# A change to a kernel

A Trainium2 kernel in Tile for eight cores. Each change is traced through the code before it is run; then its result is given, and at the end why.

## The inputs

From the reference program:

~~~python
kernel_name = 'mk_adj_preln_d1_adj_r2_890202'
_drawn_inputs = setup_float32
def setup_float32(seed: int=0):
    np.random.seed(seed)
    _w = jnp.asarray
    def _rec_inputs():
        import jax
        import jax.numpy as jnp
        _gk = jax.random.key(0)
        x = -0.0005207 + 1.001 * jax.random.normal(jax.random.fold_in(_gk, 1), (8192, 128), jnp.float32)
        _a = jax.random.bernoulli(jax.random.fold_in(_gk, 2), 0.000976562, (8192, 8192))
        _a = jnp.logical_or(_a, jnp.swapaxes(_a, -1, -2))
        _a = jnp.logical_or(_a, jnp.eye(8192, dtype=bool))
        _af = _a.astype(jnp.float32)
        _af = _af * jax.random.uniform(jax.random.fold_in(_gk, 3), (8192, 8192), jnp.float32, 0.05, 1)
        adj = _af
        return (x, adj)
    x, adj = _rec_inputs()
    def _L0_gnn_setup():
        import jax, jax.numpy as jnp
        import numpy as np
        N = 8192
        IN_DIM = 128
        OUT_DIM = 128
        def _message(X, A, W):
            deg = jnp.sum(A, axis=1, keepdims=True)
            A_norm = A / jnp.where(deg > 0, deg, 1.0)
            return A_norm @ X @ W
        key = jax.random.key(0)
        k1, k2, k3, k4 = jax.random.split(key, 4)
        X = jax.random.normal(k1, (N, IN_DIM), dtype=jnp.float32)
        A = jax.random.uniform(k2, (N, N), dtype=jnp.float32)
        W_in = jax.random.normal(k3, (IN_DIM, OUT_DIM), dtype=jnp.float32) / np.sqrt(IN_DIM)
        W_out = jax.random.normal(k4, (IN_DIM, OUT_DIM), dtype=jnp.float32) / np.sqrt(IN_DIM)
        return {'X': X, 'A': A, 'W_in': W_in, 'W_out': W_out}
    _L0_gnn_all = _L0_gnn_setup()
    _L0_gnn_in = {k: v for k, v in _L0_gnn_all.items() if k in ('W_in', 'W_out')}
    del _L0_gnn_all
    return {'x': x, 'adj': adj, 'L0_gnn_W_in': _L0_gnn_in['W_in'], 'L0_gnn_W_out': _L0_gnn_in['W_out']}
def setup_float32(seed=0):
    import zlib
    import numpy as np
    out = dict(_drawn_inputs(seed))
    spreads = {}
    factors = {}
    for name, (base, spread) in spreads.items():
        noise = np.random.default_rng([zlib.crc32(name.encode()), seed]).standard_normal(out[name].shape)
        drawn = base * np.exp(spread * noise) if base else spread * noise
        out[name] = jnp.asarray(drawn.astype(out[name].dtype))
    for name, factor in factors.items():
        out[name] = (out[name] * factor).astype(out[name].dtype)
    return out
def setup_inputs():
    return {k: jnp.asarray(v).astype(jnp.bfloat16) for k, v in setup_float32(0).items()}
~~~

## The kernel

This version passes the check below.

~~~python
import concourse.bass as bass
import concourse.tile as tile
from concourse import mybir
from concourse.masks import make_identity
from contextlib import ExitStack
FP32 = mybir.dt.float32
BF16 = mybir.dt.bfloat16
U32 = mybir.dt.uint32
ALU = mybir.AluOpType
ACTF = mybir.ActivationFunctionType
GROUPS = [list(range(8))]
EPS = 1e-5
W = 130
ZW = 260
RING = 6
def input_shard_spec():
    return {}
def kernel(tc, ins, outs):
    nc = tc.nc
    x, adj = ins["x"], ins["adj"]
    w_in, w_out = ins["L0_gnn_W_in"], ins["L0_gnn_W_out"]
    out = outs[0]
    with ExitStack() as es:
        const = es.enter_context(tc.tile_pool(name="const", bufs=1))
        lpool = es.enter_context(tc.tile_pool(name="lpool", bufs=RING))
        tpool = es.enter_context(tc.tile_pool(name="tpool", bufs=2))
        zpool = es.enter_context(tc.tile_pool(name="zpool", bufs=2))
        ps = es.enter_context(
            tc.tile_pool(name="ps", bufs=1, space=bass.MemoryType.PSUM)
        )
        pid = nc.sync.partition_id()
        xs = const.tile([128, 4, 256], BF16, name="xs")
        xv = x[:, :].rearrange("(g k c q s) d -> c g q k (s d)", g=4, k=4, c=8, s=2)
        for g in range(4):
            nc.sync.dma_start(
                out=xs[32 * g : 32 * g + 32, :, :],
                in_=xv[bass.ds(pid, 1), g, :, :, :].rearrange("o q k e -> (o q) k e"),
            )
        wi = const.tile([128, 128], BF16, name="wi")
        wo = const.tile([128, 128], BF16, name="wo")
        nc.scalar.dma_start(out=wi[:], in_=w_in[:, :])
        nc.scalar.dma_start(out=wo[:], in_=w_out[:, :])
        av = adj[:, :].rearrange(
            "(a t c r s) (g k j) -> c t k g r s a j", a=4, t=4, c=8, s=2, g=4, k=4
        )
        lt = {}
        def load(kp, t2):
            t = lpool.tile([128, 2, 4, 512], BF16, name="lt")
            lt[kp, t2] = t
            for g in range(4):
                nc.sync.dma_start(
                    out=t[32 * g : 32 * g + 32, :, :, :],
                    in_=av[bass.ds(pid, 1), t2, kp, g, :, :, :, :].rearrange(
                        "o r s a j -> (o r) s a j"
                    ),
                )
        gran = [(kp, t2) for kp in range(4) for t2 in range(4)]
        for n in range(2):
            load(*gran[n])
        ident = const.tile([128, 128], BF16, name="ident")
        make_identity(nc, ident[:])
        sel = const.tile([128, 4, 4, 32], BF16, name="sel")
        for g in range(4):
            nc.gpsimd.tensor_copy(
                sel[:, :, g, :], ident[:].rearrange("p (a r) -> p a r", a=4)
            )
        gall = const.tile([128, 4, 8, 2 * W], BF16, name="gall")
        zrecv = [const.tile([128, 8, ZW], BF16, name=f"zrecv{k}") for k in range(4)]
        oall = const.tile([128, 4, 8, 256], BF16, name="oall")
        cc = es.enter_context(
            tc.collective(
                replica_groups=GROUPS,
                shared_outs=[gall[:], *[z[:] for z in zrecv], oall[:]],
                sems=12,
            )
        )
        st = const.tile([128, 8, 6], FP32, name="st")
        mv = const.tile([128, 8, 2], FP32, name="mv")
        rstd = const.tile([128, 8], FP32, name="rstd")
        epst = const.tile([128, 1], FP32, name="epst")
        nc.gpsimd.memset(epst[:], EPS)
        hn = const.tile([128, 8, 128], BF16, name="hn")
        hT = const.tile([128, 8, 128], BF16, name="hT")
        h4 = const.tile([128, 4, 8, 128], BF16, name="h4")
        gmine = const.tile([128, 4, 2, W], BF16, name="gmine")
        nc.gpsimd.memset(gmine[:, :, :, 128:130], 1.0)
        def norm(kp):
            ts = (2 * kp, 2 * kp + 1)
            for t in ts:
                nc.vector.bn_stats(st[:, t, :], xs[:, kp, 128 * (t % 2) : 128 * (t % 2) + 128])
            for t in ts:
                nc.vector.bn_aggr(mv[:, t, :], st[:, t, :])
            rs = rstd[:, 2 * kp : 2 * kp + 2]
            nc.scalar.activation(
                rs, mv[:, 2 * kp : 2 * kp + 2, 1], ACTF.Sqrt, bias=epst[:]
            )
            nc.vector.reciprocal(rs, rs)
            for t in ts:
                nc.vector.tensor_scalar(
                    hn[:, t, :],
                    xs[:, kp, 128 * (t % 2) : 128 * (t % 2) + 128],
                    mv[:, t, 0:1],
                    rstd[:, t : t + 1],
                    op0=ALU.subtract,
                    op1=ALU.mult,
                )
        def project(kp):
            pt = ps.tile([128, 2, 128], BF16, name="y0")
            for s in range(2):
                nc.tensor.transpose(pt[:, s, :], hn[:, 2 * kp + s, :], ident[:])
            nc.vector.tensor_scalar(
                hT[:, 2 * kp : 2 * kp + 2, :], pt[:], 0.0, None, op0=ALU.max
            )
            pg = ps.tile([128, 2, 128], FP32, name="y1")
            for s in range(2):
                nc.tensor.matmul(
                    pg[:, s, :], lhsT=hT[:, 2 * kp + s, :], rhs=wi[:], start=True, stop=True
                )
            nc.vector.tensor_copy(gmine[:, kp, :, 0:128], pg[:])
            inc = cc.remote_dma_broadcast_einops(
                gall[:, kp, :, :],
                gmine[:, kp, :, :].rearrange("p s w -> p (s w)"),
                remote_sem=cc.sems[kp],
                repeat="R p f -> S p R f",
            )
            cc.wait_inc(cc.sems[kp], inc, acquire=[gall[:, kp, :, :]])
        def spread(kp):
            for a2 in range(2):
                ph = ps.tile([128, 2, 256], FP32, name=("y2", "m")[a2])
                for aa in range(2):
                    nc.tensor.matmul(
                        ph[:, aa, :],
                        lhsT=sel[:, 2 * a2 + aa, :, :].rearrange("p g r -> p (g r)"),
                        rhs=hn[:, 2 * kp : 2 * kp + 2, :].rearrange("p t d -> p (t d)"),
                        start=True,
                        stop=True,
                    )
                dst = h4[:, 2 * a2 : 2 * a2 + 2, 2 * kp : 2 * kp + 2, :].rearrange(
                    "p a t d -> p a (t d)"
                )
                nc.scalar.activation(dst, ph[:], ACTF.Relu)
        norm(0)
        project(0)
        spread(0)
        for n in range(2, 16):
            load(*gran[n])
        for kp in range(1, 4):
            norm(kp)
            project(kp)
            spread(kp)
        zb = {}
        tt = {}
        zs = {}
        yb = [None] * 3
        junk_a = const.tile([128, 1024], BF16, name="junk_a")
        junk_v = const.tile([128, 512], BF16, name="junk_v")
        xo = const.tile([128, 8, 128], FP32, name="xo")
        omine = const.tile([128, 4, 256], BF16, name="omine")
        def do_z(kp, t2):
            if t2 == 0:
                zb[kp] = [ps.tile([128, 512], FP32, name=f"z{g}") for g in range(4)]
                zs[kp] = zpool.tile([128, 8, ZW], BF16, name="zs")
            for s in range(2):
                for a in range(4):
                    for g in range(4):
                        nc.tensor.matmul(
                            zb[kp][g][:],
                            lhsT=h4[32 * g : 32 * g + 32, a, 2 * t2 + s, :],
                            rhs=lt[kp, t2][32 * g : 32 * g + 32, s, a, :],
                            start=(t2 == 0 and s == 0 and a == 0),
                            stop=(t2 == 3 and s == 1 and a == 3),
                            tile_position=(32 * g, 0),
                        )
            if t2 == 3:
                for g in range(4):
                    dst = zs[kp][:, :, 64 * g : 64 * g + 64]
                    src = zb[kp][g][:].rearrange("p (c j) -> p c j", c=8)
                    if g % 2:
                        nc.scalar.copy(dst, src)
                    else:
                        nc.vector.tensor_copy(dst, src)
        def do_t(kp, t2):
            if t2 == 0:
                tt[kp] = tpool.tile([128, 8, 1024, 2], BF16, name="tt")
            src = (
                lt[kp, t2][:]
                .rearrange("p s a j -> p (s a j)")
                .bitcast(U32)
                .rearrange("p (a b c) -> p b a c", a=8, b=8)
            )
            dst = (
                tt[kp][:]
                .rearrange("p b i s -> p (b i s)")
                .bitcast(U32)
                .rearrange("p (b t a r) -> p t b a r", b=8, t=4, a=8)
            )
            for b in range(0, 8, 4):
                nc.vector.transpose(dst[:, t2, b : b + 4, :, :], src[:, b : b + 4, :, :])
        def do_c(kp):
            cs = zs[kp][:].rearrange("p c w -> p (c w)").bitcast(FP32)
            for b in range(8):
                for s in range(2):
                    acc = cs[:, 130 * b + 128 + s : 130 * b + 129 + s]
                    if (2 * b + s) % 4 == 3:
                        nc.vector.scalar_tensor_tensor(
                            junk_v[:],
                            tt[kp][:, b, 0:512, s],
                            1.0,
                            tt[kp][:, b, 512:1024, s],
                            op0=ALU.mult,
                            op1=ALU.add,
                            accum_out=acc,
                        )
                    else:
                        nc.scalar.activation(
                            junk_a[:], tt[kp][:, b, :, s], ACTF.Copy, accum_out=acc
                        )
        def send_z(kp):
            inc = cc.remote_dma_broadcast_einops(
                zrecv[kp][:],
                zs[kp][:],
                remote_sem=cc.sems[4 + kp],
                rearrange="R p S f -> S p R f",
            )
            cc.wait_inc(cc.sems[4 + kp], inc, acquire=[zrecv[kp][:]])
        def do_y(kp, t2):
            if yb[0] is None:
                for i in range(3):
                    yb[i] = ps.tile([128, 3, 129], FP32, name=f"y{i}")
            for i in (2 * t2, 2 * t2 + 1):
                for b in range(8):
                    for s in range(2):
                        nc.tensor.matmul(
                            yb[i // 3][:, i % 3, :],
                            lhsT=tt[kp][:, b, 128 * i : 128 * i + 128, s],
                            rhs=gall[:, kp, b, s * W : s * W + 129],
                            start=(kp == 0 and b == 0 and s == 0 and i % 3 == 0),
                            stop=(kp == 3 and b == 7 and s == 1),
                            skip_group_check=True,
                        )
        def guarded_reciprocal(dst, src, name):
            ok = const.tile([128, 2], FP32, name=name)
            nc.vector.tensor_scalar(ok[:], src, 0.0, None, op0=ALU.is_gt)
            nc.vector.tensor_mul(dst, src, ok[:])
            nc.vector.tensor_scalar(
                ok[:], ok[:], -1.0, 1.0, op0=ALU.mult, op1=ALU.add
            )
            nc.vector.tensor_add(dst, dst, ok[:])
            nc.vector.reciprocal(dst, dst)
        def do_xo(kp):
            cdeg = const.tile([128, 2], FP32, name=f"cdeg{kp}")
            rc = const.tile([128, 2], FP32, name=f"rc{kp}")
            cr = zrecv[kp][:].rearrange("p c w -> p (c w)").bitcast(FP32)
            cr = cr.rearrange("p (c w) -> p w c", c=8)
            nc.vector.tensor_reduce(
                cdeg[:], cr[:, 128:130, :], axis=mybir.AxisListType.X, op=ALU.add
            )
            guarded_reciprocal(rc[:], cdeg[:], f"okc{kp}")
            pz = ps.tile([128, 2, 128], FP32, name="m")
            for s in range(2):
                for c in range(8):
                    nc.tensor.matmul(
                        pz[:, s, :],
                        lhsT=zrecv[kp][:, c, 0:256].rearrange("p (m s) -> p s m", s=2)[
                            :, s, :
                        ],
                        rhs=wo[:],
                        start=(c == 0),
                        stop=(c == 7),
                    )
            for s in range(2):
                nc.vector.scalar_tensor_tensor(
                    xo[:, 2 * kp + s, :],
                    pz[:, s, :],
                    rc[:, s : s + 1],
                    xs[:, kp, 128 * s : 128 * s + 128],
                    op0=ALU.mult,
                    op1=ALU.add,
                )
        ov = out[:, :].rearrange("(g k c q s) d -> k g q c (s d)", g=4, k=4, c=8, s=2)
        def finish(kp):
            rdeg = const.tile([128, 2], FP32, name=f"rdeg{kp}")
            rr = const.tile([128, 2], FP32, name=f"rr{kp}")
            for s in range(2):
                i = 2 * kp + s
                nc.vector.tensor_copy(rdeg[:, s : s + 1], yb[i // 3][:, i % 3, 128:129])
            guarded_reciprocal(rr[:], rdeg[:], f"okr{kp}")
            for s in range(2):
                i = 2 * kp + s
                nc.vector.scalar_tensor_tensor(
                    omine[:, kp, 128 * s : 128 * s + 128],
                    yb[i // 3][:, i % 3, 0:128],
                    rr[:, s : s + 1],
                    xo[:, i, :],
                    op0=ALU.mult,
                    op1=ALU.add,
                )
            inc = cc.remote_dma_broadcast_einops(
                oall[:, kp, :, :],
                omine[:, kp, :],
                remote_sem=cc.sems[8 + kp],
                repeat="R p f -> S p R f",
            )
            cc.wait_inc(cc.sems[8 + kp], inc, acquire=[oall[:, kp, :, :]])
            for g in range(4):
                (nc.sync if g % 2 else nc.scalar).dma_start(
                    out=ov[kp, g, :, :, :], in_=oall[32 * g : 32 * g + 32, kp, :, :]
                )
        def pairs(kp, t2s):
            for t2 in t2s:
                do_z(kp, t2)
                do_t(kp, t2)
        pairs(0, (0, 1))
        do_y(0, 0)
        do_y(0, 1)
        pairs(0, (2, 3))
        do_c(0)
        send_z(0)
        do_y(0, 2)
        do_y(0, 3)
        pairs(1, (0, 1))
        do_y(1, 0)
        do_y(1, 1)
        pairs(1, (2, 3))
        do_c(1)
        send_z(1)
        do_xo(0)
        do_y(1, 2)
        do_y(1, 3)
        pairs(2, (0, 1, 2, 3))
        do_c(2)
        send_z(2)
        do_xo(1)
        do_y(2, 0)
        pairs(3, (0, 1, 2))
        do_y(2, 1)
        do_xo(2)
        pairs(3, (3,))
        do_c(3)
        send_z(3)
        do_y(3, 0)
        finish(0)
        do_y(3, 1)
        finish(1)
        do_y(2, 2)
        do_y(3, 2)
        finish(2)
        do_y(2, 3)
        do_xo(3)
        do_y(3, 3)
        finish(3)
~~~

## The check

Each version is built for the chip and then run in the instruction-level simulator with its race detector on. The run must end, and the outputs must be finite and agree with the reference within bounds. A version can fail by a data race, a semaphore race, a deadlock, NaN or inf, wrong values, a read of memory that it has not written, or a refusal by the build. The simulator fills memory that was never written with NaN and refuses most reads of bytes that still belong to an earlier tile. Tile gives a tile its slot at its first write; tiles of one tag take their slots in the order in which the code first writes them, while other ready work may be reordered; a deadlock over slots is found when the kernel is built.

## Change 1, to the kernel above

~~~diff
--- before.py
+++ after.py
@@ -67,11 +67,13 @@
         gall = const.tile([128, 4, 8, 2 * W], BF16, name="gall")
         zrecv = [const.tile([128, 8, ZW], BF16, name=f"zrecv{k}") for k in range(4)]
         oall = const.tile([128, 4, 8, 256], BF16, name="oall")
+        c3 = const.tile([128, 8, 2, 2], FP32, name="c3")
+        c3recv = const.tile([128, 8, 2, 2], FP32, name="c3recv")
         cc = es.enter_context(
             tc.collective(
                 replica_groups=GROUPS,
-                shared_outs=[gall[:], *[z[:] for z in zrecv], oall[:]],
-                sems=12,
+                shared_outs=[gall[:], *[z[:] for z in zrecv], oall[:], c3recv[:]],
+                sems=13,
             )
         )
         st = const.tile([128, 8, 6], FP32, name="st")
@@ -84,39 +86,58 @@
         h4 = const.tile([128, 4, 8, 128], BF16, name="h4")
         gmine = const.tile([128, 4, 2, W], BF16, name="gmine")
         nc.gpsimd.memset(gmine[:, :, :, 128:130], 1.0)
-        def norm(kp):
-            ts = (2 * kp, 2 * kp + 1)
-            for t in ts:
-                nc.vector.bn_stats(st[:, t, :], xs[:, kp, 128 * (t % 2) : 128 * (t % 2) + 128])
-            for t in ts:
+        def stats(kp):
+            for t in (2 * kp, 2 * kp + 1):
+                d0 = 128 * (t % 2)
+                nc.vector.bn_stats(st[:, t, :], xs[:, kp, d0 : d0 + 128])
+            for t in (2 * kp, 2 * kp + 1):
                 nc.vector.bn_aggr(mv[:, t, :], st[:, t, :])
-            rs = rstd[:, 2 * kp : 2 * kp + 2]
+        def root(t0, t1):
             nc.scalar.activation(
-                rs, mv[:, 2 * kp : 2 * kp + 2, 1], ACTF.Sqrt, bias=epst[:]
-            )
-            nc.vector.reciprocal(rs, rs)
-            for t in ts:
+                rstd[:, t0:t1], mv[:, t0:t1, 1], ACTF.Sqrt, bias=epst[:]
+            )
+        def recip(t0, t1):
+            nc.vector.reciprocal(rstd[:, t0:t1], rstd[:, t0:t1])
+        def scale(kp):
+            for t in (2 * kp, 2 * kp + 1):
+                d0 = 128 * (t % 2)
                 nc.vector.tensor_scalar(
                     hn[:, t, :],
-                    xs[:, kp, 128 * (t % 2) : 128 * (t % 2) + 128],
+                    xs[:, kp, d0 : d0 + 128],
                     mv[:, t, 0:1],
                     rstd[:, t : t + 1],
                     op0=ALU.subtract,
                     op1=ALU.mult,
                 )
+        def spread(kp, a2):
+            ph = ps.tile([128, 2, 256], FP32, name=("y2", "m")[a2])
+            for aa in range(2):
+                nc.tensor.matmul(
+                    ph[:, aa, :],
+                    lhsT=sel[:, 2 * a2 + aa, :, :].rearrange("p g r -> p (g r)"),
+                    rhs=hn[:, 2 * kp : 2 * kp + 2, :].rearrange("p t d -> p (t d)"),
+                    start=True,
+                    stop=True,
+                )
+            dst = h4[:, 2 * a2 : 2 * a2 + 2, 2 * kp : 2 * kp + 2, :].rearrange(
+                "p a t d -> p a (t d)"
+            )
+            return dst, ph
         def project(kp):
             pt = ps.tile([128, 2, 128], BF16, name="y0")
             for s in range(2):
                 nc.tensor.transpose(pt[:, s, :], hn[:, 2 * kp + s, :], ident[:])
-            nc.vector.tensor_scalar(
-                hT[:, 2 * kp : 2 * kp + 2, :], pt[:], 0.0, None, op0=ALU.max
-            )
+            d0, p0 = spread(kp, 0)
+            d1, p1 = spread(kp, 1)
+            nc.scalar.activation(hT[:, 2 * kp : 2 * kp + 2, :], pt[:], ACTF.Relu)
+            nc.vector.tensor_scalar(d1, p1[:], 0.0, None, op0=ALU.max)
             pg = ps.tile([128, 2, 128], FP32, name="y1")
             for s in range(2):
                 nc.tensor.matmul(
                     pg[:, s, :], lhsT=hT[:, 2 * kp + s, :], rhs=wi[:], start=True, stop=True
                 )
-            nc.vector.tensor_copy(gmine[:, kp, :, 0:128], pg[:])
+            nc.scalar.copy(gmine[:, kp, :, 0:128], pg[:])
+            nc.scalar.activation(d0, p0[:], ACTF.Relu)
             inc = cc.remote_dma_broadcast_einops(
                 gall[:, kp, :, :],
                 gmine[:, kp, :, :].rearrange("p s w -> p (s w)"),
@@ -124,30 +145,8 @@
                 repeat="R p f -> S p R f",
             )
             cc.wait_inc(cc.sems[kp], inc, acquire=[gall[:, kp, :, :]])
-        def spread(kp):
-            for a2 in range(2):
-                ph = ps.tile([128, 2, 256], FP32, name=("y2", "m")[a2])
-                for aa in range(2):
-                    nc.tensor.matmul(
-                        ph[:, aa, :],
-                        lhsT=sel[:, 2 * a2 + aa, :, :].rearrange("p g r -> p (g r)"),
-                        rhs=hn[:, 2 * kp : 2 * kp + 2, :].rearrange("p t d -> p (t d)"),
-                        start=True,
-                        stop=True,
-                    )
-                dst = h4[:, 2 * a2 : 2 * a2 + 2, 2 * kp : 2 * kp + 2, :].rearrange(
-                    "p a t d -> p a (t d)"
-                )
-                nc.scalar.activation(dst, ph[:], ACTF.Relu)
-        norm(0)
-        project(0)
-        spread(0)
         for n in range(2, 16):
             load(*gran[n])
-        for kp in range(1, 4):
-            norm(kp)
-            project(kp)
-            spread(kp)
         zb = {}
         tt = {}
         zs = {}
@@ -156,6 +155,10 @@
         junk_v = const.tile([128, 512], BF16, name="junk_v")
         xo = const.tile([128, 8, 128], FP32, name="xo")
         omine = const.tile([128, 4, 256], BF16, name="omine")
+        slot_of = {0: (0, 0), 2: (0, 1), 3: (0, 2), 1: (1, 0), 4: (1, 1), 5: (1, 2), 6: (2, 0), 7: (2, 1)}
+        def y_of(i):
+            bank, slot = slot_of[i]
+            return yb[bank][:, slot, :]
         def do_z(kp, t2):
             if t2 == 0:
                 zb[kp] = [ps.tile([128, 512], FP32, name=f"z{g}") for g in range(4)]
@@ -171,14 +174,14 @@
                             stop=(t2 == 3 and s == 1 and a == 3),
                             tile_position=(32 * g, 0),
                         )
-            if t2 == 3:
-                for g in range(4):
-                    dst = zs[kp][:, :, 64 * g : 64 * g + 64]
-                    src = zb[kp][g][:].rearrange("p (c j) -> p c j", c=8)
-                    if g % 2:
-                        nc.scalar.copy(dst, src)
-                    else:
-                        nc.vector.tensor_copy(dst, src)
+        def evac_z(kp):
+            for g in range(4):
+                dst = zs[kp][:, :, 64 * g : 64 * g + 64]
+                src = zb[kp][g][:].rearrange("p (c j) -> p c j", c=8)
+                if g % 2:
+                    nc.scalar.copy(dst, src)
+                else:
+                    nc.vector.tensor_copy(dst, src)
         def do_t(kp, t2):
             if t2 == 0:
                 tt[kp] = tpool.tile([128, 8, 1024, 2], BF16, name="tt")
@@ -196,25 +199,44 @@
             )
             for b in range(0, 8, 4):
                 nc.vector.transpose(dst[:, t2, b : b + 4, :, :], src[:, b : b + 4, :, :])
-        def do_c(kp):
-            cs = zs[kp][:].rearrange("p c w -> p (c w)").bitcast(FP32)
+        def column_sums(kp, acc_of, i0, i1, on_dve):
+            half = (i1 - i0) // 2
             for b in range(8):
                 for s in range(2):
-                    acc = cs[:, 130 * b + 128 + s : 130 * b + 129 + s]
-                    if (2 * b + s) % 4 == 3:
+                    if 2 * b + s in on_dve:
                         nc.vector.scalar_tensor_tensor(
-                            junk_v[:],
-                            tt[kp][:, b, 0:512, s],
+                            junk_v[:, 0:half],
+                            tt[kp][:, b, i0 : i0 + half, s],
                             1.0,
-                            tt[kp][:, b, 512:1024, s],
+                            tt[kp][:, b, i0 + half : i1, s],
                             op0=ALU.mult,
                             op1=ALU.add,
-                            accum_out=acc,
+                            accum_out=acc_of(b, s),
                         )
                     else:
                         nc.scalar.activation(
-                            junk_a[:], tt[kp][:, b, :, s], ACTF.Copy, accum_out=acc
+                            junk_a[:, 0 : i1 - i0],
+                            tt[kp][:, b, i0:i1, s],
+                            ACTF.Copy,
+                            accum_out=acc_of(b, s),
                         )
+        def do_c(kp):
+            cs = zs[kp][:].rearrange("p c w -> p (c w)").bitcast(FP32)
+            column_sums(
+                kp,
+                lambda b, s: cs[:, 130 * b + 128 + s : 130 * b + 129 + s],
+                0,
+                1024,
+                (3, 7, 11, 15),
+            )
+        def do_c3(h):
+            column_sums(
+                3,
+                lambda b, s: c3[:, b, s, h : h + 1],
+                512 * h,
+                512 * h + 512,
+                (2, 5, 8, 11, 13, 15),
+            )
         def send_z(kp):
             inc = cc.remote_dma_broadcast_einops(
                 zrecv[kp][:],
@@ -223,6 +245,14 @@
                 rearrange="R p S f -> S p R f",
             )
             cc.wait_inc(cc.sems[4 + kp], inc, acquire=[zrecv[kp][:]])
+        def send_c3():
+            inc = cc.remote_dma_broadcast_einops(
+                c3recv[:].rearrange("p c s h -> p c (s h)"),
+                c3[:].rearrange("p c s h -> p c (s h)"),
+                remote_sem=cc.sems[12],
+                rearrange="R p S f -> S p R f",
+            )
+            cc.wait_inc(cc.sems[12], inc, acquire=[c3recv[:]])
         def do_y(kp, t2):
             if yb[0] is None:
                 for i in range(3):
@@ -231,31 +261,34 @@
                 for b in range(8):
                     for s in range(2):
                         nc.tensor.matmul(
-                            yb[i // 3][:, i % 3, :],
+                            y_of(i),
                             lhsT=tt[kp][:, b, 128 * i : 128 * i + 128, s],
                             rhs=gall[:, kp, b, s * W : s * W + 129],
-                            start=(kp == 0 and b == 0 and s == 0 and i % 3 == 0),
+                            start=(kp == 0 and b == 0 and s == 0 and slot_of[i][1] == 0),
                             stop=(kp == 3 and b == 7 and s == 1),
                             skip_group_check=True,
                         )
-        def guarded_reciprocal(dst, src, name):
-            ok = const.tile([128, 2], FP32, name=name)
-            nc.vector.tensor_scalar(ok[:], src, 0.0, None, op0=ALU.is_gt)
-            nc.vector.tensor_mul(dst, src, ok[:])
-            nc.vector.tensor_scalar(
-                ok[:], ok[:], -1.0, 1.0, op0=ALU.mult, op1=ALU.add
-            )
-            nc.vector.tensor_add(dst, dst, ok[:])
+        def guarded_reciprocal(dst, src, low):
+            nc.vector.tensor_scalar(low, src, 0.0, None, op0=ALU.is_le)
+            nc.vector.scalar_tensor_tensor(
+                dst, src, 0.0, low, op0=ALU.max, op1=ALU.add
+            )
             nc.vector.reciprocal(dst, dst)
+        rc = const.tile([128, 8], FP32, name="rc")
+        rr = const.tile([128, 8], FP32, name="rr")
+        low = const.tile([128, 8], FP32, name="low")
+        cdeg = const.tile([128, 8], FP32, name="cdeg")
+        def do_rc(kp):
+            two = slice(2 * kp, 2 * kp + 2)
+            if kp == 3:
+                cr, axis = c3recv[:].rearrange("p c s h -> p s c h"), mybir.AxisListType.XY
+            else:
+                cr = zrecv[kp][:].rearrange("p c w -> p (c w)").bitcast(FP32)
+                cr = cr.rearrange("p (c w) -> p w c", c=8)[:, 128:130, :]
+                axis = mybir.AxisListType.X
+            nc.vector.tensor_reduce(cdeg[:, two], cr, axis=axis, op=ALU.add)
+            guarded_reciprocal(rc[:, two], cdeg[:, two], low[:, two])
         def do_xo(kp):
-            cdeg = const.tile([128, 2], FP32, name=f"cdeg{kp}")
-            rc = const.tile([128, 2], FP32, name=f"rc{kp}")
-            cr = zrecv[kp][:].rearrange("p c w -> p (c w)").bitcast(FP32)
-            cr = cr.rearrange("p (c w) -> p w c", c=8)
-            nc.vector.tensor_reduce(
-                cdeg[:], cr[:, 128:130, :], axis=mybir.AxisListType.X, op=ALU.add
-            )
-            guarded_reciprocal(rc[:], cdeg[:], f"okc{kp}")
             pz = ps.tile([128, 2, 128], FP32, name="m")
             for s in range(2):
                 for c in range(8):
@@ -272,25 +305,30 @@
                 nc.vector.scalar_tensor_tensor(
                     xo[:, 2 * kp + s, :],
                     pz[:, s, :],
-                    rc[:, s : s + 1],
+                    rc[:, 2 * kp + s : 2 * kp + s + 1],
                     xs[:, kp, 128 * s : 128 * s + 128],
                     op0=ALU.mult,
                     op1=ALU.add,
                 )
         ov = out[:, :].rearrange("(g k c q s) d -> k g q c (s d)", g=4, k=4, c=8, s=2)
         def finish(kp):
-            rdeg = const.tile([128, 2], FP32, name=f"rdeg{kp}")
-            rr = const.tile([128, 2], FP32, name=f"rr{kp}")
-            for s in range(2):
-                i = 2 * kp + s
-                nc.vector.tensor_copy(rdeg[:, s : s + 1], yb[i // 3][:, i % 3, 128:129])
-            guarded_reciprocal(rr[:], rdeg[:], f"okr{kp}")
+            two = slice(2 * kp, 2 * kp + 2)
+            if kp == 0:
+                for i in range(2):
+                    guarded_reciprocal(
+                        rr[:, i : i + 1], y_of(i)[:, 128:129], low[:, i : i + 1]
+                    )
+            else:
+                bank, slot = slot_of[2 * kp]
+                guarded_reciprocal(
+                    rr[:, two], yb[bank][:, slot : slot + 2, 128], low[:, two]
+                )
             for s in range(2):
                 i = 2 * kp + s
                 nc.vector.scalar_tensor_tensor(
                     omine[:, kp, 128 * s : 128 * s + 128],
-                    yb[i // 3][:, i % 3, 0:128],
-                    rr[:, s : s + 1],
+                    y_of(i)[:, 0:128],
+                    rr[:, i : i + 1],
                     xo[:, i, :],
                     op0=ALU.mult,
                     op1=ALU.add,
@@ -306,46 +344,102 @@
                 (nc.sync if g % 2 else nc.scalar).dma_start(
                     out=ov[kp, g, :, :, :], in_=oall[32 * g : 32 * g + 32, kp, :, :]
                 )
-        def pairs(kp, t2s):
-            for t2 in t2s:
-                do_z(kp, t2)
-                do_t(kp, t2)
-        pairs(0, (0, 1))
+        es.enter_context(
+            tc.manual_schedule(
+                engines={
+                    mybir.EngineType.PE,
+                    mybir.EngineType.DVE,
+                    mybir.EngineType.Activation,
+                }
+            )
+        )
+        stats(0)
+        root(0, 2)
+        stats(1)
+        recip(0, 2)
+        scale(0)
+        stats(2)
+        stats(3)
+        root(2, 8)
+        recip(2, 8)
+        scale(1)
+        project(0)
+        do_z(0, 0)
+        scale(2)
+        do_t(0, 0)
+        project(1)
+        scale(3)
+        do_z(0, 1)
+        do_t(0, 1)
+        project(2)
+        project(3)
         do_y(0, 0)
         do_y(0, 1)
-        pairs(0, (2, 3))
+        do_t(0, 2)
+        do_t(0, 3)
+        do_z(0, 2)
+        do_z(0, 3)
+        evac_z(0)
         do_c(0)
         send_z(0)
         do_y(0, 2)
         do_y(0, 3)
-        pairs(1, (0, 1))
+        do_t(1, 0)
+        do_t(1, 1)
+        do_z(1, 0)
+        do_z(1, 1)
         do_y(1, 0)
         do_y(1, 1)
-        pairs(1, (2, 3))
+        do_t(1, 2)
+        do_t(1, 3)
+        do_z(1, 2)
+        do_z(1, 3)
+        evac_z(1)
         do_c(1)
         send_z(1)
-        do_xo(0)
         do_y(1, 2)
         do_y(1, 3)
-        pairs(2, (0, 1, 2, 3))
+        do_t(2, 0)
+        do_t(2, 1)
+        do_rc(0)
+        do_xo(0)
+        do_z(2, 0)
+        do_z(2, 1)
+        do_z(2, 2)
+        do_t(2, 2)
+        do_t(2, 3)
+        do_z(2, 3)
+        evac_z(2)
         do_c(2)
         send_z(2)
+        do_y(2, 0)
+        do_rc(1)
         do_xo(1)
-        do_y(2, 0)
-        pairs(3, (0, 1, 2))
+        do_t(3, 0)
+        do_t(3, 1)
+        do_c3(0)
+        do_z(3, 0)
+        do_z(3, 1)
+        do_t(3, 2)
+        do_z(3, 2)
         do_y(2, 1)
-        do_xo(2)
-        pairs(3, (3,))
-        do_c(3)
+        do_t(3, 3)
+        do_z(3, 3)
+        evac_z(3)
         send_z(3)
+        do_c3(1)
+        send_c3()
         do_y(3, 0)
         finish(0)
         do_y(3, 1)
         finish(1)
+        do_rc(2)
         do_y(2, 2)
+        do_xo(2)
         do_y(3, 2)
         finish(2)
         do_y(2, 3)
+        do_rc(3)
         do_xo(3)
         do_y(3, 3)
         finish(3)
~~~

### Trace

1. The diff, in order.
 - New const tiles `c3` and `c3recv`, each [128, 8, 2, 2] FP32 (128 bytes per partition). `c3recv` joins `shared_outs`, and `sems` goes from 12 to 13.
 - `norm` splits into `stats`, `root`, `recip`, `scale`. `spread` moves into `project`, with ReLUs and copies redistributed over ACT and DVE; PSUM tags y0, y1, y2, m are unchanged.
 - `slot_of`/`y_of` renumber the accumulators inside the banks of `yb`.
 - `evac_z` leaves `do_z`. `do_c` becomes `column_sums`; for kp = 3 `do_c3(h)` writes `c3`, and `send_c3` uses `cc.sems[12]`.
 - `guarded_reciprocal` is rewritten; `rc`, `rr`, `low`, `cdeg` become [128, 8]; `do_rc` is new; `finish` reads through `slot_of`.
 - `manual_schedule` fixes the order on PE, DVE and Activation, and the closing call list is rewritten.

2. Normalisation. `root(0, 2)` follows `stats(0)`, which writes mv tiles 0 and 1. `root(2, 8)` follows `stats(1)`, `stats(2)` and `stats(3)`, which write tiles 2 to 7. `recip(0, 2)` precedes `scale(0)`, and `recip(2, 8)` precedes `scale(1)`, `scale(2)` and `scale(3)`. Every `rstd` element has a writer before its reader.

3. Does `project` block itself under a fixed order?
 - PE for kp = 0: two transposes to y0, two matmuls to y2, two to m, then the `pg` matmuls, which need `hT`.
 - ACT: `hT` from `pt`, then the copy of `pg`, then ReLU of `p0`. DVE: `tensor_scalar(d1, p1[:], ...)`.
 - None of these waits for a later item on its own engine. For kp = 1, `pt` needs y0 back after ACT's `hT` of kp = 0, and m back after DVE's `d1`, which stands before `scale(2)`.
 - `scale(1)` precedes `project(0)`, `scale(2)` precedes `project(1)`, and `scale(3)` precedes `project(2)`. No cycle appears.
 - ScalarE and VectorE may both read PSUM, and all their outputs here are in SBUF.

4. Is `h4` ready for each `do_z`? `do_z(0, 0)` reads t = 0, 1, written by `project(0)`. `do_z(0, 1)` reads t = 2, 3 after `project(1)`. `do_z(0, 2)` and `do_z(0, 3)` read t = 4 to 7 after `project(2)` and `project(3)`. Both halves of `a` are covered by `d0` and `d1`.

5. Accumulator slots. Can a start flag wipe another sum's bits?
 - For kp = 0, `do_y(0, 0)` starts i = 0 (bank 0, slot 0) and i = 1 (bank 1, slot 0), each first in its bank.
 - `do_y(0, 1)` takes i = 2, 3 to bank 0 slots 1, 2 without start. `do_y(0, 2)` takes i = 4, 5 to bank 1 slots 1, 2. `do_y(0, 3)` starts i = 6 in bank 2 and continues with i = 7 in slot 1.
 - The Trainium skill's PSUM page says that a `first_mm` matmul clears the bits of its whole bank, and that later groups with clear bits overwrite and then add. Each bank has one start, issued first, and the columns are disjoint, so the sums stand.
 - `finish(1)` reads bank 0 slots 1:3 (i = 2, 3), `finish(2)` bank 1 slots 1:3 (i = 4, 5), `finish(3)` bank 2 slots 0:2 (i = 6, 7). `finish(0)` handles its two banks separately. All agree with `slot_of`.
 - Before each `finish`, the four kp contributions are issued: for i = 4, 5, `do_y(2, 2)` and `do_y(3, 2)` precede `finish(2)`; for i = 6, 7, `do_y(2, 3)` and `do_y(3, 3)` precede `finish(3)`.

6. Slots of `tt` (two). `tt[2]` is first written by `do_t(2, 0)` after the calls `do_c(0)`, `do_y(0, 2)`, `do_y(0, 3)`. `tt[3]` is first written by `do_t(3, 0)`, after `do_c(1)` and `do_y(1, 3)`. The late `do_y(2, 2)` and `do_y(2, 3)` read `tt[2]`, whose slot no later tile takes. No slot cycle.

7. `lt` ring of six. Granule n + 6 needs both `do_z` and `do_t` of granule n. On PE and DVE alike granules are consumed in rising order, and no item ahead needs a granule more than five beyond the oldest unreleased one: `do_t(0, 2)` and `do_t(0, 3)` run before `do_z(0, 2)` within granules 0 to 3. This closes.

8. Partial column sums. `do_c3(0)` reads i = 0..511 of `tt[3]`. `dst` puts t in blocks of 256 i, so `do_t(3, 0)` and `do_t(3, 1)` have written them. `do_c3(1)` reads 512..1023 after `do_t(3, 2)` and `do_t(3, 3)`. Each h writes 16 elements of `c3`, so all 32 are written before `send_c3`. The DVE form uses half = 256 and ACT writes `junk_a[:, 0:512]`; both fit.

9. `do_rc(3)` reduces `c3recv` as "p s c h" over c and h into [128, 2], waiting by `cc.wait_inc(cc.sems[12], ...)`. Index 12 exists with `sems=13`, and no other send uses it. `do_rc` for kp 0, 1, 2 precedes the matching `do_xo`.

10. Reciprocal guard. src = 5 gives low = 0 and dst = 5; src = 0 gives low = 1 and dst = 1. Only `src` may lie in PSUM, while `low` is in SBUF, so the one-PSUM-input rule holds. Same meaning as before for degrees that are not negative.

11. What was removed along with `do_c(3)`? `zs` rows are ZW = 260 bf16 per c. `evac_z` writes `zs[kp][:, :, 64 * g : 64 * g + 64]` for g = 0..3, that is columns 0 to 255. Columns 256 to 259 are the two FP32 sums, at float offsets 130·b + 128 and 130·b + 129, written only by `do_c`.
 - kp = 0, 1, 2: `do_c(kp)` stands before `send_z(kp)`. All 260 columns are written.
 - kp = 3: the calls are `evac_z(3)`, `send_z(3)`, `do_c3(1)`, `send_c3()`. `do_c3` writes `c3[:, b, s, h : h + 1]`, not `zs[3]`.

12. Does the send avoid those columns? `send_z` passes `zs[kp][:]`, all 8 × 260 elements, for every kp. So for kp = 3 it reads, for each of eight c, four bf16 columns (8 bytes) that nothing wrote under the tile `zs[3]`.

13. What lies in those bytes? `zpool` has bufs=2: `zs[0]` and `zs[2]` take one slot, `zs[1]` and `zs[3]` the other. `zs[3]` gets its slot at the first copy of `evac_z(3)`. The tail columns still hold the sums `do_c(1)` wrote for `zs[1]`, so they belong to an earlier tile. The check refuses such a read.

14. Does it matter that nobody uses the tail? `do_rc(3)` reads `c3recv`, and `do_xo(3)` reads only `zrecv[3][:, c, 0:256]`. The output values would not change. The refusal concerns the source read itself, however, which happens in the send. A stale finite value does not turn this into a numerical error.

15. Weighing. Values, accumulator bits, slot order and semaphores close in the printed lines. How `manual_schedule` works inside is not printed. The unwritten tail of `zs[3]` is read on every schedule, since no instruction anywhere writes it. The forecast is a refused read, at `send_z(3)`, of bytes still holding the earlier tile's data.

Verdict before the run: it reads memory that it has not written, or goes out of bounds (chance of passing: 4 in 100).

### Result

The version read memory that it had not written, or went out of bounds.

~~~text
concourse.bass_interp.WorkerFailure: Worker process crashed during simulation: 1 (exit code 1), 2 (exit code 1), 4 (exit code 1), 5 (exit code 1), 6 (exit code 1), 7 (exit code 1), 8 (exit code 1)
Worker 1 raised RuntimeError: Attempt to read data for sbuf tensor zs_1195 (id: 58) accessed memory that's potentially conflicting with
- zs_645 (line 165, id: 54)
(The other workers' errors are in this exception's `raised`, and on stderr.)
~~~

## Trying a fix

Steps 11 to 13 found it. `zs_1195` is `zs[3]` and `zs_645` likely `zs[1]`, both allocated at line 165; `send_z(3)` reads columns 256:260, still owned by the older tile. Zeroing them supplies the missing write and keeps the sums in `c3`.

~~~diff
--- before.py
+++ after.py
@@ -183,4 +183,6 @@
                 else:
                     nc.vector.tensor_copy(dst, src)
+            if kp == 3:
+                nc.vector.memset(zs[kp][:, :, 256:260], 0.0)
         def do_t(kp, t2):
             if t2 == 0:
~~~

`evac_z(3)` now writes all 260 columns of `zs[3]` before `send_z(3)`, so the new tile owns every byte sent. The memset follows copies on the same DVE queue and waits for nothing new, takes no space and changes no count; the zeros land in columns that `do_xo(3)` never reads. The remaining risk is a second fault, hidden behind the crash, in the new `c3` exchange or in `finish`. Chance of passing: 88 in 100.

The patched version passed the check.

The run confirms that the tail of `zs[3]` was the unwritten read, since the patch adds a write to that tile alone; the patched version was not run on a chip. The patch cures the fault and keeps the `c3` exchange. It gives up nothing of the change, but costs one more DVE instruction and still sends eight unused bytes per row. Sending only columns 0:256 for kp = 3 would be another place, untested.

## Why change 1 failed

The deciding rule is the check's own: it refuses most reads of bytes that still belong to an earlier tile, this send's source read among them, whether or not anyone uses the values. Before the change, `do_c(3)` wrote the two sums of each row ahead of `send_z(3)`, so the whole-tile send was covered. By the code, a chip would carry stale padding into columns no one consumes, leaving the output unharmed; only the checker objects.

The trace in hindsight. Step 11 decided it by listing the writers of columns 256 to 259, and steps 12 and 13 carried it to the refused read. Step 7 holds: `do_z` and `do_t` are the readers of the `lt` tiles, and in call order the furthest lead is one granule, as where `do_t(0, 3)` takes granule 3 while `do_z(0, 2)` has still to release granule 2. Step 15 leaves the working of `manual_schedule` open; the patched version keeps that schedule and passes.

To carry over. When a change moves part of a tile's contents to another buffer, check that every later whole-tile read, a remote send included, still finds each column written under that tile, above all where the pool reuses slots.
